# A change to a kernel

A Trainium2 kernel in Tile for eight cores. Each change is traced through the code before it is run; then its result is given, and at the end why.

## The inputs

From the reference program:

~~~python
kernel_name = 'mk_conv_seq_d1_conv_nchw256_3f3193'
~~~

The reference program's inputs, by name, type and shape, before any split over the cores:

~~~text
x: bfloat16 [32, 256, 28, 28]
L0_conv_w_conv1: bfloat16 [256, 256, 4, 3]
L0_conv_w_center: bfloat16 [256, 256, 1, 1]
L0_conv_b_center: bfloat16 [256]
L0_conv_gamma: bfloat16 [256]
L0_conv_beta: bfloat16 [256]
~~~

## The kernel

This version passes the check below. Lines that stand in the diff are not repeated here, as marked.

~~~python
import ml_dtypes
import numpy as np
from concourse import mybir, bass
from concourse.libnrt import PhysicalAddress
from concourse.replica_groups import get_dma_mask_from_physical, logical_to_physical_core_id
BF = mybir.dt.bfloat16
F32 = mybir.dt.float32
ALU = mybir.AluOpType
ACTF = mybir.ActivationFunctionType
ENG = mybir.EngineType
AXX = mybir.AxisListType.X
EPS = 1e-5
NI = 4
HW = 784
def input_shard_spec():
    return {"x": (("core_a", "core_b", "hbm"), None, None, None)}
TAPS = [(-1, 1.0), (1, 1.0), (2, 1.0), (4, 1.0), (5, 1.0), (0, 1 / 2), (3, 1 / 2),
        (7, 1 / 11), (10, 1 / 11), (8, 1 / 11), (11, 1 / 11), (6, 1 / 14), (9, 1 / 14)]
VALID = [(0, 28, 0, 28), (0, 27, 0, 28), (0, 27, 1, 28), (1, 28, 0, 28), (1, 28, 0, 27),
         (0, 28, 0, 27), (0, 28, 1, 28),
# ... lines 21 to 144 stand in the diff
                    return wt[o][bi][:, 2 * (t - a) + ct, c0:c0 + n]
        def add(o_, a_, b_):
            nc.vector.tensor_tensor(o_, a_, b_, ALU.add)
        def rows(t):
# ... lines 149 to 161 stand in the diff
        def pool_image(i):
            X = rows(xc[i][:])
# ... lines 164 to 181 stand in the diff
                dy, dx = SHIFT[t]
                return xc[i][:, ct].rearrange("p (r c) -> p r c", c=28)[:, r0 + dy:r1 + dy, c0 + dx:c1 + dx]
            if t == 5:
                return v2[i][:, ct, r0 + 1:r1 + 1, c0 + 1:c1 + 1]
            if t == 6:
                return v2[i][:, ct, r0:r1, c0 - 1:c1 - 1]
            if t == 8:
                return b32[i][:, ct, r0 - a + 2:r1 - a + 2, 1:29]
            if t == 10:
# ... lines 191 to 242 stand in the diff
                m, e2, var, a, nm, sh = (tot[:, q:q + 1] for q in range(6))
                gamma, beta, bias = (par[:, g, q:q + 1] for q in range(3))
                nc.vector.scalar_tensor_tensor(var, m, m, e2, ALU.mult, ALU.subtract, reverse1=True)
                nc.vector.scalar_tensor_tensor(nm, m, bias, bias, ALU.add, ALU.subtract, reverse1=True)
                nc.vector.tensor_scalar(var, var, 0.0, EPS, ALU.max, ALU.add)
                nc.scalar.activation(var, var, ACTF.Sqrt)
                nc.vector.reciprocal(var, var)
# ... lines 250 to 286 stand in the diff
                for arm in tc.SwitchCoreId([ENG.Pool, ENG.SP], n=128):
# ... lines 288 to 430 stand in the diff
~~~

## The check

Each version is built for the chip and then run in the instruction-level simulator with its race detector on. The run must end, and the outputs must be finite and agree with the reference within bounds. A version can fail by a data race, a semaphore race, a deadlock, NaN or inf, wrong values, a read of memory that it has not written, or a refusal by the build. The simulator fills memory that was never written with NaN and refuses most reads of bytes that still belong to an earlier tile. Tile gives a tile its slot at its first write; tiles of one tag take their slots in the order in which the code first writes them, while other ready work may be reordered; a deadlock over slots is found when the kernel is built.

## Change 1, to the kernel above

~~~diff
--- before.py
+++ after.py
@@ -21,124 +21,125 @@
          (0, 26, 0, 28), (2, 28, 0, 28), (0, 27, 2, 28), (1, 28, 0, 26), (0, 28, 0, 26), (0, 28, 2, 28)]
 SHIFT = [(0, 0), (1, 0), (1, -1), (-1, 0), (-1, 1)]
 WBATCH = [(0, 1), (1, 5), (5, 7), (7, 11), (11, 13)]
-ORDER = [0, 1, 2, 3, 4, 5, 6, 7, 8, 9, 10, 11, 12]
-GROUPS = [(0, 128, 1), (128, 64, 2), (192, 32, 4), (224, 32, 4)]
+L0A, L0B, L1A, L1B = [0, 1, 2, 3, 4], [5, 6], [7, 9, 11], [8, 10, 12]
+ORDER = L0A + L0B + L1A + L1B
+GROUPS = [(0, 64, 2), (64, 64, 2), (128, 64, 2), (192, 32, 4), (224, 32, 4)]
+NEAR, FAR = ((1, 1), (4, 2)), ((2, 2), (6, 2))
 def kernel(tc, ins, outs):
     nc = tc.nc
     x = ins["x"].rearrange("i c h w -> c i (h w)")
-    w1 = ins["L0_conv_w_conv1"]
+    xi = ins["x"].rearrange("i c h w -> i c (h w)")
+    w1 = ins["L0_conv_w_conv1"].rearrange("o c h w -> o c (h w)")
     wc = ins["L0_conv_w_center"]
     out = outs[0].rearrange("i c h w -> i c (h w)")
-    ident_np = np.eye(128, dtype=np.float32)
-    sel_np = np.zeros((128, 3, 128), np.float32)
+    sel_np = np.zeros((128, 2, 128), np.float32)
     p = np.arange(128)
-    for k, (m, wgt) in enumerate([(128, 1 / 8), (64, 1 / 16), (32, 1 / 32)]):
+    for k, (m, wgt) in enumerate([(64, 1 / 16), (32, 1 / 32)]):
         sel_np[:, k, :] = ((p[:, None] % m) == (p[None, :] % m)) * wgt
-    ident_d = nc.inline_tensor(ident_np.astype(ml_dtypes.bfloat16))
-    sel_d = nc.inline_tensor(sel_np.reshape(128, 384))
+    ident_d = nc.inline_tensor(np.eye(128, dtype=np.float32).astype(ml_dtypes.bfloat16))
+    sel_d = nc.inline_tensor(sel_np.reshape(128, 256))
     with (
         tc.sbuf_pool(name="sb", bufs=1) as pool,
-        tc.sbuf_pool(name="rot", bufs=2) as rot,
         tc.psum_pool(name="ps", bufs=1) as pp,
         tc.tile_pool(name="dr", bufs=1, space=bass.MemoryType.DRAM) as dpool,
     ):
         xc = [pool.tile([128, 2, HW], BF, name=f"xc{i}") for i in range(NI)]
         v2 = [pool.tile([128, 2, 29, 28], BF, name=f"v2_{i}") for i in range(NI)]
         S = [[pool.tile([128, 2, VALID[t][1] - VALID[t][0], VALID[t][3] - VALID[t][2]], BF, name=f"s{t}_{i}")
-              for i in range(NI)] for t in (7, 9, 11)]
-        b32 = [pool.tile([128, 2, 33, 32], BF, name=f"b32_{i}") for i in range(NI)]
-        b33 = [pool.tile([128, 2, 30, 32], BF, name=f"b33_{i}") for i in range(NI)]
-        b34 = [pool.tile([128, 2, 31, 32], BF, name=f"b34_{i}") for i in range(NI)]
-        arena = pool.tile([128, 18944], BF, name="arena")
+              for i in range(NI)] for t in L1A]
+        b32 = [pool.tile([128, 2, 33, 30], BF, name=f"b32_{i}") for i in range(NI)]
+        b33 = [pool.tile([128, 2, 30, 30], BF, name=f"b33_{i}") for i in range(NI)]
+        b34 = [pool.tile([128, 2, 31, 30], BF, name=f"b34_{i}") for i in range(NI)]
+        RX, RXD = 7 * 2 * HW, 8 * HW
+        arena = pool.tile([128, RX + RXD + 2], BF, name="arena")
         used = [0]
         def carve(*shape):
             n = int(np.prod(shape))
             v = arena[:, used[0]:used[0] + n]
             used[0] += n
+            assert used[0] <= RX + RXD
             if len(shape) == 3:
                 v = v.rearrange("p (a b c) -> p a b c", a=shape[0], b=shape[1])
             elif len(shape) == 2:
                 v = v.rearrange("p (a b) -> p a b", a=shape[0])
             return v
-        h2s = [carve(2, 36, 32) for k in range(2)]
-        h5s = [carve(2, 36, 32) for k in range(2)]
-        h3 = carve(2, 36, 32)
-        wr = [carve(128, 12) for ct in range(2)]
-        wraw = [wr, wr]
+        h2s = [carve(2, 37, 30) for k in range(2)]
+        h5s = [carve(2, 32, 30) for k in range(2)]
+        h3 = carve(2, 32, 30)
+        wraw = carve(256, 12)
         wcr = carve(2, 256)
-        wt = [[carve(2 * (b - a), 128) for (a, b) in WBATCH],
-              [pool.tile([128, 2 * (b - a), 128], BF, name=f"wt1_{a}")[:] for (a, b) in WBATCH]]
         warm = carve(512)
-        rxA = arena[:, 0:7 * 2 * HW].rearrange("p (s i f) -> p s i f", s=7, i=2)
-        rxD = arena[:, 7 * 2 * HW:7 * 2 * HW + 8 * HW].rearrange("p (s f) -> p s f", s=8)
+        rx = arena[:, 0:RX].rearrange("p (s q f) -> p s q f", s=7, q=2)
+        rxD = arena[:, RX:RX + RXD].rearrange("p (s f) -> p s f", s=8)
+        wt = [[pool.tile([128, 2 * (b - a), 128], BF, name=f"wt{o}_{a}") for (a, b) in WBATCH] for o in range(2)]
+        ident = pool.tile([128, 128], BF, name="ident")
+        sel = pool.tile([128, 2, 128], F32, name="sel")
+        ones8 = pool.tile([8, 1], F32, name="ones8")
+        zero_t = pool.tile([1, 1], F32, name="zero_t")
+        prm = pool.tile([3, 256], BF, name="prm")
+        prmx = pool.tile([3, 5, 128], BF, name="prmx")
+        par = pool.tile([128, 5, 3], F32, name="par")
+        held = [pool.tile([128, 392], F32, name=f"held{k}") for k in range(2)]
+        res = [pool.tile([128, 2, HW], BF, name=f"res{g}") for g in range(3)] + [pool.tile([128, 1, HW], BF, name="res3")]
         resD = pool.tile([128, 8, HW], BF, name="resD")
         mvD = pool.tile([128, 8, 2], F32, name="mvD")
-        ident = pool.tile([128, 128], BF, name="ident")
-        sel = pool.tile([128, 3, 128], F32, name="sel")
-        ones8 = pool.tile([8, 1], F32, name="ones8")
-        zero_t = pool.tile([128, 1], F32, name="zero_t")
-        convA = pool.tile([128, NI, HW], BF, name="convA")
-        prm = pool.tile([3, 256], BF, name="prm")
-        prmx = pool.tile([3, 4, 128], BF, name="prmx")
-        par = pool.tile([128, 4, 3], F32, name="par")
-        ys = [convA, pool.tile([128, 2, HW], BF, name="y1"), pool.tile([128, 1, HW], BF, name="y2")]
-        res = [None, pool.tile([128, 2, HW], BF, name="res1"), pool.tile([128, 1, HW], BF, name="res2"), resD]
-        rs = [pool.tile([8, 256], F32, name=f"rs{g}") for g in range(3)]
-        recvA = dpool.tile([8, 128, 2, HW], BF, name="recvA")
-        recv = [None] + [dpool.tile([8, 128, 4 // GROUPS[g][2], HW], BF, name=f"recv{g}") for g in (1, 2)]
-        fence = dpool.tile([1, 2], F32, name="fence")
-        def load_x(eng, i):
-            eng.dma_start(out=xc[i][:], in_=x[:, i, :].rearrange("(k p) f -> p k f", p=128))
-        nc.sync.dma_start(out=ident[:], in_=nc_const(nc, ident_d))
-        load_x(nc.sync, 0)
-        nc.scalar.dma_start(out=wcr[:], in_=wc.rearrange("(o p) c h w -> p o (c h w)", p=128))
-        w1r = w1.rearrange("o c h w -> o c (h w)")
-        for ct in range(2):
-            nc.sync.dma_start(out=wraw[0][ct], in_=w1r[0:128, ct * 128:ct * 128 + 128, :])
-        for i in range(1, NI):
-            load_x(nc.sync, i)
+        ys = [pool.tile([128, 2, HW], BF, name=f"y{g}") for g in range(2)]
+        ys += [ys[0], pool.tile([128, 1, HW], BF, name="y3")]
+        rs = [pool.tile([8, 256], F32, name=f"rs{g}") for g in range(4)]
+        recv1 = dpool.tile([8, 2, 128, HW], BF, name="recv1")
+        recv3 = dpool.tile([8, 128, HW], BF, name="recv3")
+        def load_x(i):
+            nc.sync.dma_start(out=xc[i][:], in_=x[:, i, :].rearrange("(k p) f -> p k f", p=128))
+        def load_w(a, n):
+            nc.sync.dma_start(out=wraw[a % 128:a % 128 + n], in_=w1[a:a + n])
+        nc.sync.dma_start(out=ident[:], in_=ident_d[:, :])
+        nc.scalar.dma_start(out=wcr, in_=wc.rearrange("(o p) c h w -> p o (c h w)", p=128))
+        load_x(0)
+        load_w(0, 64)
+        load_x(1)
+        load_w(64, 64)
+        load_x(2)
+        load_x(3)
         for i in (2, 3):
             nc.sync.dma_start(out=v2[i][:, :, 0:28, :].rearrange("p k r c -> p k (r c)"),
                               in_=x[:, i, :].rearrange("(k p) f -> p k f", p=128))
         def late_loads():
-            for ct in range(2):
-                nc.sync.dma_start(out=wraw[1][ct], in_=w1r[128:256, ct * 128:ct * 128 + 128, :])
+            load_w(128, 128)
             for k, nm in enumerate(("gamma", "beta", "b_center")):
                 nc.sync.dma_start(out=prm[k:k + 1, :], in_=ins["L0_conv_" + nm].rearrange("(a c) -> a c", a=1))
-            nc.sync.dma_start(out=sel[:].rearrange("p a b -> p (a b)"), in_=nc_const(nc, sel_d))
-            for pr in range(2):
-                nc.sync.dma_start(out=res[1][:, pr, :], in_=ins["x"][2 * pr:2 * pr + 2, 128:192].rearrange("i c h w -> i c (h w)"))
-            for g in (2, 3):
-                c0 = GROUPS[g][0]
-                nc.sync.dma_start(out=res[g][:, 0, :], in_=ins["x"][:, c0:c0 + 32].rearrange("i c h w -> i c (h w)"))
+            nc.sync.dma_start(out=sel[:].rearrange("p a b -> p (a b)"), in_=sel_d[:, :])
+            for g, (c0, n, par_imgs) in enumerate(GROUPS):
+                for q in range(4 // par_imgs):
+                    dst = resD[:, 0, :] if g == 4 else res[g][:, q, :]
+                    nc.sync.dma_start(out=dst, in_=xi[par_imgs * q:par_imgs * (q + 1), c0:c0 + n])
         nc.vector.memset(warm, 0.0)
         nc.vector.memset(ones8[:], 1.0)
         nc.vector.memset(zero_t[:], 0.0)
         for k in range(2):
-            nc.vector.memset(h2s[k], 0.0)
-        nc.vector.memset(h3[:, :, 3:4, 0:30], 0.0)
-        nc.vector.memset(h3[:, :, 32:34, 0:30], 0.0)
-        def borders(i):
-            if i < 2:
-                nc.gpsimd.memset(h5s[i][:, :, 2:4, :], 0.0)
-                nc.gpsimd.memset(h5s[i][:, :, 32:34, :], 0.0)
-                nc.gpsimd.memset(h5s[i][:, :, 4:32, 28:32], 0.0)
-            nc.gpsimd.memset(b32[i][:, :, 0:2, :], 0.0)
-            nc.gpsimd.memset(b32[i][:, :, 31:33, :], 0.0)
-            nc.gpsimd.memset(b32[i][:, :, 2:31, 30:32], 0.0)
-            nc.gpsimd.memset(b33[i][:, :, :, 30:32], 0.0)
-            nc.gpsimd.memset(b34[i][:, :, :, 30:32], 0.0)
-        def prep_weights(o):
-            for bi, (a, b) in enumerate(WBATCH):
-                pt = pp.tile([128, 1024], BF, name="wps", tag="conv", bufs=7)
-                n = 0
+            nc.vector.memset(h2s[k][:, :, 0:4, :], 0.0)
+            nc.vector.memset(h2s[k][:, :, 32:37, :], 0.0)
+            nc.vector.memset(h2s[k][:, :, 4:32, 0:1], 0.0)
+            nc.vector.memset(h5s[k][:, :, 0:2, :], 0.0)
+            nc.vector.memset(h5s[k][:, :, 30:32, :], 0.0)
+            nc.vector.memset(h5s[k][:, :, 2:30, 28:30], 0.0)
+        nc.vector.memset(h3[:, :, 1:2, :], 0.0)
+        nc.vector.memset(h3[:, :, 30:32, :], 0.0)
+        for i in range(NI):
+            nc.vector.memset(b32[i][:, :, 0:2, :], 0.0)
+            nc.vector.memset(b32[i][:, :, 31:33, :], 0.0)
+        def prep_weights(o, p0, n, batches, tag):
+            for bi in batches:
+                a, b = WBATCH[bi]
+                pt = pp.tile([128, 1024], BF, name="wps", tag=tag, bufs=7 if tag == "conv" else 1)
+                k = 0
                 for t in range(a, b):
                     for ct in range(2):
                         bn = TAPS[t][0]
-                        src = wcr[:, o, ct * 128:ct * 128 + 128] if bn < 0 else wraw[o][ct][:, :, bn]
-                        nc.tensor.transpose(pt[:, n * 128:n * 128 + 128], src, ident[:])
-                        n += 1
-                nc.scalar.activation(wt[o][bi].rearrange("p a b -> p (a b)"), pt[:, 0:n * 128], ACTF.Copy, scale=TAPS[a][1])
+                        src = wcr[p0:p0 + n, o, ct * 128:ct * 128 + 128] if bn < 0 else wraw[p0:p0 + n, ct * 128:ct * 128 + 128, bn]
+                        nc.tensor.transpose(pt[:, k * n:k * n + n], src, ident[p0:p0 + n, p0:p0 + n])
+                        k += 1
+                nc.scalar.activation(wt[o][bi][:, :, p0:p0 + n], pt[:, 0:k * n].rearrange("p (a b) -> p a b", b=n),
+                                     ACTF.Copy, scale=TAPS[a][1])
         def wblk(o, t, ct, c0, n):
             for bi, (a, b) in enumerate(WBATCH):
                 if a <= t < b:
@@ -149,13 +150,15 @@
             return t.rearrange("p k (r c) -> p k r c", c=28)
         def flat(t, a, n):
             return t.rearrange("p k r c -> p k (r c)")[:, :, a:a + n]
+        def accumulate(dst, src):
+            nc.gpsimd.dma_start(out=dst, in_=src, accum_op=ALU.add)
         def pair_rows(i):
             src = rows(xc[i][:])
             if i < 2:
                 nc.gpsimd.tensor_tensor(v2[i][:, :, 1:28, :], src[:, :, 0:27, :], src[:, :, 1:28, :], ALU.add)
                 nc.gpsimd.tensor_copy(v2[i][:, :, 0:29:28, :], src[:, :, 0:28:27, :])
             else:
-                nc.gpsimd.dma_start(out=flat(v2[i][:], 28, 756), in_=xc[i][:, :, 0:756], accum_op=ALU.add)
+                accumulate(flat(v2[i][:], 28, 756), xc[i][:, :, 0:756])
                 nc.gpsimd.tensor_copy(v2[i][:, :, 28, :], src[:, :, 27, :])
         def edges(i):
             nc.scalar.activation(h2s[i % 2][:, :, 4:32, 1:30:28], rows(xc[i][:])[:, :, :, 0:28:27], ACTF.Copy)
@@ -164,18 +167,19 @@
             h2, h5 = h2s[i % 2], h5s[i % 2]
             B2, B3, B4 = b32[i], b33[i], b34[i]
             add(h2[:, :, 4:32, 2:29], X[:, :, :, 0:27], X[:, :, :, 1:28])
-            add(h3[:, :, 4:32, 0:28], h2[:, :, 4:32, 0:28], X)
-            nc.vector.tensor_copy(h3[:, :, 4:32, 28:30], h2[:, :, 4:32, 28:30])
-            add(h5[:, :, 4:32, 0:28], h2[:, :, 4:32, 0:28], h3[:, :, 4:32, 2:30])
-            add(B2[:, :, 2:31, 0:30], h3[:, :, 3:32, 0:30], h3[:, :, 4:33, 0:30])
-            nc.gpsimd.tensor_tensor(S[0][i][:], B2[:, :, 5:31, 1:29], h5[:, :, 8:34, 0:28], ALU.add)
-            add(B3[:, :, :, 0:30], B2[:, :, 1:31, 0:30], h3[:, :, 4:34, 0:30])
-            add(B4[:, :, :, 0:30], B2[:, :, 0:31, 0:30], B2[:, :, 2:33, 0:30])
+            add(h3[:, :, 2:30, 0:28], h2[:, :, 4:32, 0:28], X)
+            nc.vector.tensor_copy(h3[:, :, 2:30, 28:30], h2[:, :, 4:32, 28:30])
+            add(h5[:, :, 2:30, 0:28], h2[:, :, 4:32, 0:28], h3[:, :, 2:30, 2:30])
+            add(B2[:, :, 2:31, :], h3[:, :, 1:30, :], h3[:, :, 2:31, :])
+            nc.gpsimd.tensor_tensor(S[0][i][:], B2[:, :, 5:31, 1:29], h5[:, :, 6:32, 0:28], ALU.add)
+            add(B3[:], B2[:, :, 1:31, :], h3[:, :, 2:32, :])
+            add(B4[:], B2[:, :, 0:31, :], B2[:, :, 2:33, :])
             add(S[1][i][:], B3[:, :, 3:30, 0:26], h2[:, :, 8:35, 0:26])
-            add(S[2][i][:], B4[:, :, 3:31, 4:30], h2[:, :, 8:36, 5:31])
-            nc.gpsimd.dma_start(out=flat(B2[:], 2 * 32 + 1, 25 * 32 + 28), in_=flat(h5, 2 * 32, 25 * 32 + 28), accum_op=ALU.add)
-            nc.gpsimd.dma_start(out=flat(B3[:], 4, 26 * 32 + 26), in_=flat(h2, 32 + 5, 26 * 32 + 26), accum_op=ALU.add)
-            nc.gpsimd.dma_start(out=flat(B4[:], 0, 27 * 32 + 26), in_=flat(h2, 0, 27 * 32 + 26), accum_op=ALU.add)
+            late = flat(h2, 8 * 30 + 5, 28 * 30).rearrange("p k (r c) -> p k r c", c=30)[:, :, :, 0:26]
+            add(S[2][i][:], B4[:, :, 3:31, 4:30], late)
+            accumulate(flat(B2[:], 2 * 30 + 1, 25 * 30 + 28), flat(h5, 0, 25 * 30 + 28))
+            accumulate(flat(B3[:], 4, 26 * 30 + 26), flat(h2, 30 + 5, 26 * 30 + 26))
+            accumulate(flat(B4[:], 0, 27 * 30 + 26), flat(h2, 0, 27 * 30 + 26))
         def moving(t, ct, i, r0, r1):
             a, b, c0, c1 = VALID[t]
             if t < 5:
@@ -191,52 +195,58 @@
                 return b33[i][:, ct, r0 - a:r1 - a, 4:30]
             if t == 12:
                 return b34[i][:, ct, r0 - a:r1 - a, 0:26]
-            return S[(t - 7) // 2][i][:, ct, r0 - a:r1 - a, :]
-        def new_tile():
+            return S[L1A.index(t)][i][:, ct, r0 - a:r1 - a, :]
+        def conv_tile():
             return pp.tile([128, 512], F32, name="cps", tag="conv", bufs=7)
-        def conv_taps(ps, g, imgs, h, taps):
+        def stat_tile():
+            return pp.tile([128, 512], F32, name="sps", tag="stat", bufs=1)
+        def conv_taps(ps, g, q, h, taps, js=None):
             c0, n, par_imgs = GROUPS[g]
             for t in taps:
                 a, b, x0, x1 = VALID[t]
                 r0, r1 = max(a, 14 * h), min(b, 14 * h + 14)
                 for ct in range(2):
-                    for j, i in enumerate(imgs):
+                    for j in js or range(par_imgs):
                         o_ = ps[j * n:(j + 1) * n, 0:392].rearrange("p (r c) -> p r c", c=28)[:, r0 - 14 * h:r1 - 14 * h, x0:x1]
-                        kw = {} if n == 128 else dict(tile_position=(0, j * n))
-                        nc.tensor.matmul(o_, lhsT=wblk(c0 // 128, t, ct, c0 % 128, n), rhs=moving(t, ct, i, r0, r1),
-                                         start=(t == 0 and ct == 0), stop=(t == ORDER[-1] and ct == 1), **kw)
-        groups = [list(range(8))]
+                        nc.tensor.matmul(o_, lhsT=wblk(c0 // 128, t, ct, c0 % 128, n), rhs=moving(t, ct, q * par_imgs + j, r0, r1),
+                                         start=(t == ORDER[0] and ct == 0), stop=(t == ORDER[-1] and ct == 1),
+                                         tile_position=(0, j * n))
         with tc.manual_schedule(engines={ENG.PE, ENG.DVE, ENG.Activation, ENG.Pool, ENG.SP}), tc.collective(
-                replica_groups=groups, sems=10,
-                shared_outs=[r[:] for r in rs] + [rxA, rxD, resD[:], mvD[:], recvA[:], recv[1][:], recv[2][:]]) as cc:
-            sem_stats, sem_A, sem_data = cc.sems[0:3], cc.sems[3:5], {1: cc.sems[5], 2: cc.sems[6]}
-            sem_res, sem_mvD, sem_rawD = cc.sems[7:10]
+                replica_groups=[list(range(8))], sems=15,
+                shared_outs=[r[:] for r in rs] + [arena[:, RX + RXD:], resD[:], mvD[:], recv1[:], recv3[:]]) as cc:
+            sem_stats = cc.sems[0:4]
+            sem_data = [cc.sems[4:6], cc.sems[6:8], cc.sems[8:10], cc.sems[10:12]]
+            sem_res, sem_mvD, sem_rawD = cc.sems[12:15]
             def to_rank0(arm, dst, src, sem):
                 r = arm.logical % 8
                 home = PhysicalAddress.from_phys(logical_to_physical_core_id(arm.logical - r))
                 m = get_dma_mask_from_physical(arm.pa.phys, home.phys)
                 cc.remote_dma(dst, src, remote_sem=sem, pid=home.pnc, routing_id=home.rid, dma_engine_mask=m)
-            def arrivals(arm, sem, times, acquire):
+            def arrivals(arm, sem, runs, times, acquire):
                 tot = 0
-                for r in range(1, 8):
-                    m = get_dma_mask_from_physical(logical_to_physical_core_id(arm.logical + r), arm.pa.phys)
-                    tot += bin(m).count("1")
+                for r, n in runs:
+                    for k in range(r, r + n):
+                        m = get_dma_mask_from_physical(logical_to_physical_core_id(arm.logical + k), arm.pa.phys)
+                        tot += bin(m).count("1")
                 cc.wait_inc(sem, times * tot, acquire=acquire)
             def moments(mv, st):
                 nc.vector.bn_aggr(mv, st[:].rearrange("p a b -> p (a b)"))
                 nc.vector.scalar_tensor_tensor(mv[:, 1:2], mv[:, 0:1], mv[:, 0:1], mv[:, 1:2], ALU.mult, ALU.add)
-            def send_stats(g, st):
+            def send_stats(g):
                 mv = pool.tile([128, 2], F32, name=f"mv{g}")
-                moments(mv[:], st)
-                pr = pp.tile([128, 512], F32, name="sps", tag="stat", bufs=1)
-                k = min(g, 2)
+                moments(mv[:], stats[g])
+                pr = stat_tile()
                 for q in range(2):
-                    nc.tensor.matmul(pr[0:1, q * 128:q * 128 + 128], lhsT=mv[:, q:q + 1], rhs=sel[:, k, :], start=True, stop=True)
+                    nc.tensor.matmul(pr[0:1, q * 128:q * 128 + 128], lhsT=mv[:, q:q + 1], rhs=sel[:, g // 3, :], start=True, stop=True)
                 row = pool.tile([1, 256], F32, name=f"row{g}")
                 nc.scalar.activation(row[:], pr[0:1, 0:256], ACTF.Copy)
                 inc = cc.remote_dma_broadcast_einops(rs[g][:], row[:], remote_sem=sem_stats[g], repeat="R p f -> S (R p) f")
                 cc.wait_inc(sem_stats[g], inc, acquire=[rs[g][:]])
-                return row
+            def totals(g):
+                pt = stat_tile()
+                for q in range(2):
+                    nc.tensor.matmul(pt[:, q:q + 1], lhsT=rs[g][:, q * 128:q * 128 + 128], rhs=ones8[:], start=True, stop=True)
+                return pt
             def coefficients(g, pt):
                 tot = pool.tile([128, 8], F32, name=f"tot{g}")
                 nc.vector.tensor_copy(tot[:, 0:2], pt[:, 0:2])
@@ -250,37 +260,6 @@
                 nc.vector.tensor_tensor(a, var, gamma, ALU.mult)
                 nc.vector.scalar_tensor_tensor(sh, nm, a, beta, ALU.mult, ALU.add)
                 return a, sh
-            def totals(g):
-                pt = pp.tile([128, 512], F32, name="sps2", tag="stat", bufs=1)
-                for q in range(2):
-                    nc.tensor.matmul(pt[:, q:q + 1], lhsT=rs[g][:, q * 128:q * 128 + 128], rhs=ones8[:], start=True, stop=True)
-                return pt
-            def epilogue(g, a, sh, k, src, resid):
-                z = rot.tile([128, 392], F32, name="z", bufs=3)
-                nc.vector.scalar_tensor_tensor(z[:], src, a, resid, ALU.mult, ALU.add)
-                dst = ys[g][:].rearrange("p i f -> p (i f)")[:, k * 392:(k + 1) * 392]
-                nc.scalar.activation(dst, z[:], ACTF.Relu, bias=sh)
-            def deliver_A(h):
-                for arm in tc.SwitchCoreId([ENG.Pool, ENG.SP], n=128):
-                    r = arm.logical % 8
-                    if r == 0:
-                        cc.wait_entry_barrier(synchronizes=[])
-                        nc.sync.dma_start(out=out[2 * h:2 * h + 2, 0:128, :].rearrange("i c f -> c i f"),
-                                          in_=convA[:, 2 * h:2 * h + 2, :])
-                        arrivals(arm, sem_A[h], 1, [recvA[:]] if h else [rxA])
-                        if h == 0:
-                            out_A(0)
-                    else:
-                        to_rank0(arm, recvA[r] if h else rxA[:, r - 1], convA[:, 2 * h:2 * h + 2, :], sem_A[h])
-            def out_A(h):
-                for s in range(1, 8):
-                    nc.sync.dma_start(out=out[4 * s + 2 * h:4 * s + 2 * h + 2, 0:128, :].rearrange("i c f -> c i f"),
-                                      in_=recvA[s] if h else rxA[:, s - 1])
-            def out_A_rest(row):
-                for arm in tc.SwitchCoreId([ENG.SP], n=128):
-                    if arm.logical % 8 == 0:
-                        nc.sync.dma_start(out=fence[:], in_=row[:, 0:2])
-                        out_A(1)
             def deliver(g):
                 c0, n, par_imgs = GROUPS[g]
                 nj = 4 // par_imgs
@@ -288,143 +267,165 @@
                     r = arm.logical % 8
                     if r == 0:
                         cc.wait_entry_barrier(synchronizes=[])
-                        for q in range(nj):
-                            nc.sync.dma_start(out=out[par_imgs * q:par_imgs * (q + 1), c0:c0 + n, :], in_=ys[g][:, q, :])
-                        arrivals(arm, sem_data[g], 1, [recv[g][:]])
-                        for q in range(nj):
-                            for i in range(par_imgs):
-                                k = q * par_imgs + i
-                                nc.sync.dma_start(
-                                    out=out[4 + k:32:4, c0:c0 + n, :].rearrange("s c f -> c s f"),
-                                    in_=recv[g][1:8, i * n:(i + 1) * n, q, :].rearrange("s c f -> c s f"))
+                        for i in range(par_imgs):
+                            nc.sync.dma_start(out=out[i:4:par_imgs, c0:c0 + n, :].rearrange("q c f -> c q f"),
+                                              in_=ys[g][i * n:(i + 1) * n, :, :])
+                        for k, runs in enumerate((NEAR, FAR)):
+                            if g == 1:
+                                acq = [recv1[s:s + m] for s, m in runs]
+                            elif g == 3:
+                                acq = [recv3[s:s + m] for s, m in runs]
+                            else:
+                                acq = [rx[:, s - 1:s + m - 1] for s, m in runs]
+                            arrivals(arm, sem_data[g][k], runs, 1, acq)
+                            for s, m in runs:
+                                if g in (1, 3):
+                                    src = recv1[s:s + m].rearrange("s q (i c) f -> c (s q i) f", c=n) if g == 1 else \
+                                        recv3[s:s + m].rearrange("s (i c) f -> c (s i) f", c=n)
+                                    nc.sync.dma_start(out=out[4 * s:4 * (s + m), c0:c0 + n, :].rearrange("m c f -> c m f"), in_=src)
+                                else:
+                                    for i in range(par_imgs):
+                                        nc.sync.dma_start(
+                                            out=out[4 * s + i:4 * (s + m):par_imgs, c0:c0 + n, :].rearrange("m c f -> c m f"),
+                                            in_=rx[i * n:(i + 1) * n, s - 1:s + m - 1].rearrange("c s q f -> c (s q) f"))
                     else:
-                        to_rank0(arm, recv[g][r], ys[g][:], sem_data[g])
+                        dst = recv1[r].rearrange("q p f -> p q f") if g == 1 else recv3[r] if g == 3 else rx[:, r - 1]
+                        far = any(s <= r < s + m for s, m in FAR)
+                        to_rank0(arm, dst, ys[g][:] if nj > 1 else ys[g][:, 0, :], sem_data[g][int(far)])
             def send_to_rank0(*sends):
                 for arm in tc.SwitchCoreId([ENG.Pool], n=128):
                     r = arm.logical % 8
                     if r:
                         for dst, src, sem in sends:
                             to_rank0(arm, dst(r), src, sem)
-            def finish_D(srcs):
-                c0, n, par_imgs = GROUPS[3]
+            def close(g):
+                a, sh = coefficients(g, totals(g))
+                dst = ys[g][:].rearrange("p i f -> p (i f)")
+                resid = res[g][:].rearrange("p i f -> p (i f)")
+                for k, src in enumerate(srcs[g]):
+                    s_ = slice(k * 392, (k + 1) * 392)
+                    nc.vector.scalar_tensor_tensor(src, src, a, resid[:, s_], ALU.mult, ALU.add)
+                    nc.scalar.activation(dst[:, s_], src, ACTF.Relu, bias=sh)
+                deliver(g)
+            def finish_last():
+                c0, n, par_imgs = GROUPS[4]
                 tot = pool.tile([128, 2], F32, name="totD")
-                pt = pp.tile([128, 512], F32, name="sps3", tag="stat", bufs=1)
+                pt = stat_tile()
                 z = [xc[k][:].rearrange("p k f -> p (k f)").bitcast(F32) for k in range(4)]
+                everyone = NEAR + FAR
                 for arm in tc.SwitchCoreId([ENG.Pool, ENG.SP, ENG.DVE, ENG.Activation, ENG.PE], n=128):
                     if arm.logical % 8:
                         continue
                     cc.wait_entry_barrier(synchronizes=[])
-                    arrivals(arm, sem_res, 1, [resD[:, 1:8, :]])
-                    arrivals(arm, sem_mvD, 1, [mvD[:, 1:8, :]])
-                    arrivals(arm, sem_rawD, 2, [rxD[:, 1:8, :]])
+                    arrivals(arm, sem_res, everyone, 1, [resD[:, 1:8, :]])
+                    arrivals(arm, sem_mvD, everyone, 1, [mvD[:, 1:8, :]])
+                    arrivals(arm, sem_rawD, everyone, 2, [rxD[:, 1:8, :]])
                     nc.vector.tensor_reduce(tot[:], mvD[:].rearrange("p r q -> p q r"), AXX, ALU.add)
-                    nc.tensor.matmul(pt[:, 0:2], lhsT=sel[:, 2, :], rhs=tot[:], start=True, stop=True)
-                    a, sh = coefficients(3, pt)
+                    nc.tensor.matmul(pt[:, 0:2], lhsT=sel[:, 1, :], rhs=tot[:], start=True, stop=True)
+                    a, sh = coefficients(4, pt)
                     for s in range(8):
                         nc.vector.scalar_tensor_tensor(z[s % 4], rxD[:, s, :], a, resD[:, s, :], ALU.mult, ALU.add)
                         nc.scalar.activation(rxD[:, s, :], z[s % 4], ACTF.Relu, bias=sh)
                         nc.sync.dma_start(out=out[4 * s:4 * s + 4, c0:c0 + n, :], in_=rxD[:, s, :])
-            wps = pp.tile([128, 512], F32, name="wps0", tag="stat", bufs=1)
-            for _ in range(10):
+            stats = {g: pool.tile([128, 2 * (4 // GROUPS[g][2]), 6], F32, name=f"st{g}") for g in range(5)}
+            srcs = {g: [] for g in range(5)}
+            act0 = pool.tile([1, 1], F32, name="act0")
+            nc.scalar.activation(act0[:], zero_t[:], ACTF.Sqrt)
+            wps = stat_tile()
+            for _ in range(8):
                 nc.tensor.matmul(wps[:], lhsT=warm[:, 0:128], rhs=warm, start=True, stop=True)
-            act0 = pool.tile([1, 1], F32, name="act0")
-            nc.scalar.activation(act0[:], zero_t[0:1, :], ACTF.Sqrt)
-            borders(0)
+            prep_weights(0, 0, 64, [0], "conv")
+            edges(0)
             pair_rows(0)
-            edges(0)
-            prep_weights(0)
-            late_loads()
+            pool_image(0)
+            pair_rows(1)
             edges(1)
-            pair_rows(1)
-            pool_image(0)
+            tiles0, tiles1 = [None] * 4, [None] * 4
+            QH = [(0, 0), (0, 1), (1, 0), (1, 1)]
+            prep_rest = [1, 2, 3, 4]
+            prep_weights(0, 0, 64, prep_rest, "conv")
+            tiles1[0], tiles1[1] = conv_tile(), conv_tile()
+            tiles0 = [conv_tile() for _ in range(4)]
+            tiles1[2] = conv_tile()
+            for k in (0, 1):
+                conv_taps(tiles0[k], 0, *QH[k], L0A)
+            for k in (0, 1):
+                conv_taps(tiles0[k], 0, *QH[k], L0B)
+            prep_weights(0, 64, 64, [0], "stat")
+            for k in (2, 3):
+                conv_taps(tiles0[k], 0, *QH[k], L0A)
+                prep_weights(0, 64, 64, [k - 1], "stat")
             pair_rows(2)
             pair_rows(3)
-            borders(1)
-            L0, L1 = ORDER[:7], ORDER[7:]
-            A = {}
-            for i, h in ((0, 0), (0, 1), (1, 0), (1, 1)):
-                A[i, h] = new_tile()
-                conv_taps(A[i, h], 0, [i], h, L0)
-            prep_weights(1)
-            for i, h in ((2, 0), (2, 1), (3, 0)):
-                A[i, h] = new_tile()
-                conv_taps(A[i, h], 0, [i], h, L0)
+            for k in (2, 3):
+                conv_taps(tiles0[k], 0, *QH[k], L0B)
+                prep_weights(0, 64, 64, [k + 1], "stat")
+            late_loads()
             pool_image(1)
-            borders(2)
             edges(2)
             pool_image(2)
-            borders(3)
             edges(3)
             pool_image(3)
+            for k in (0, 1, 2):
+                conv_taps(tiles1[k], 1, *QH[k], L0A + L0B)
+                prep_weights(1, 0, 128, [[0, 2], [1], [3]][k], "stat")
             for g, (c0, n, reps) in enumerate(GROUPS):
                 for j in range(reps):
                     nc.scalar.activation(prmx[:, g, j * n:(j + 1) * n], prm[:, c0:c0 + n], ACTF.Copy)
-            ppar = pp.tile([128, 512], F32, name="ppar", tag="stat", bufs=1)
-            for g in range(4):
-                nc.tensor.matmul(ppar[:, 3 * g:3 * g + 3], lhsT=prmx[:, g, :], rhs=ident[0:3, 0:3], start=True, stop=True)
-            nc.scalar.activation(par[:].rearrange("p a b -> p (a b)"), ppar[:, 0:12], ACTF.Copy)
-            def finish_A(i, h):
-                conv_taps(A[i, h], 0, [i], h, L1)
-                nc.scalar.activation(convA[:, i, 392 * h:392 * h + 392], A[i, h][:, 0:392], ACTF.Copy)
-            finish_A(0, 0)
-            finish_A(0, 1)
-            A[3, 1] = new_tile()
-            conv_taps(A[3, 1], 0, [3], 1, L0)
-            finish_A(1, 0)
-            finish_A(1, 1)
+            def finish(g, k, ps):
+                nc.vector.bn_stats(stats[g][:, k, :], ps)
+                srcs[g].append(ps)
+            for k in (0, 1):
+                conv_taps(tiles0[k], 0, *QH[k], L1A + L1B)
+                finish(0, k, tiles0[k][:, 0:392])
+                if k == 0:
+                    prep_weights(1, 0, 128, [4], "stat")
+                else:
+                    ppar = stat_tile()
+                    for g in range(5):
+                        nc.tensor.matmul(ppar[:, 3 * g:3 * g + 3], lhsT=prmx[:, g, :], rhs=ident[0:3, 0:3], start=True, stop=True)
+                    nc.scalar.activation(par[:].rearrange("p a b -> p (a b)"), ppar[:, 0:15], ACTF.Copy)
             send_to_rank0((lambda r: resD[:, r, :], resD[:, 0, :], sem_res))
-            stA = pool.tile([128, 8, 6], F32, name="stA")
-            for i in (2, 3):
-                for h in range(2):
-                    finish_A(i, h)
-            for i in range(NI):
-                for h in range(2):
-                    nc.vector.bn_stats(stA[:, 2 * i + h, :], convA[:, i, 392 * h:392 * h + 392])
-            def close(g):
-                a, sh = coefficients(g, totals(g))
-                for k, src in enumerate(srcs[g]):
-                    if g == 0:
-                        i, h = k // 2, k % 2
-                        resid = xc[i][:, 0, 392 * h:392 * h + 392]
+            for k in (0, 1):
+                conv_taps(tiles1[k], 1, *QH[k], L1A + L1B)
+                nc.scalar.activation(held[k][:], tiles1[k][:, 0:392], ACTF.Copy)
+                if k == 0:
+                    for taps in (L1A, L1B):
+                        for m in (2, 3):
+                            conv_taps(tiles0[m], 0, *QH[m], taps)
+                    for m in (2, 3):
+                        finish(0, m, tiles0[m][:, 0:392])
+            send_stats(0)
+            for k in (0, 1):
+                finish(1, k, held[k][:])
+            conv_taps(tiles1[2], 1, *QH[2], L1A + L1B)
+            finish(1, 2, tiles1[2][:, 0:392])
+            tiles1[3] = conv_tile()
+            conv_taps(tiles1[3], 1, *QH[3], ORDER)
+            finish(1, 3, tiles1[3][:, 0:392])
+            close(0)
+            for g in range(2, 5):
+                for k in range(2 * (4 // GROUPS[g][2])):
+                    q, h = k // 2, k % 2
+                    ps = conv_tile()
+                    if k == 0:
+                        conv_taps(ps, g, q, h, ORDER[:4])
+                        if g == 3:
+                            nc.scalar.activation(rx[:, :, 0, 0:1], sel[:, 0, 0:7].unsqueeze(2), ACTF.Copy)
+                        send_stats(g - 1)
+                        conv_taps(ps, g, q, h, ORDER[4:])
+                    elif k == 1:
+                        conv_taps(ps, g, q, h, ORDER[:8])
+                        close(g - 1)
+                        conv_taps(ps, g, q, h, ORDER[8:])
                     else:
-                        resid = res[g][:].rearrange("p i f -> p (i f)")[:, k * 392:(k + 1) * 392]
-                    epilogue(g, a, sh, k, src, resid)
-                    if g == 0 and k % 4 == 3:
-                        deliver_A(k // 4)
-                if g:
-                    deliver(g)
-            srcs = {0: [convA[:, i, 392 * h:392 * h + 392] for i in range(NI) for h in range(2)]}
-            stats = {0: stA}
-            for g in range(1, 4):
-                c0, n, par_imgs = GROUPS[g]
-                nj = 4 // par_imgs
-                srcs[g] = []
-                stats[g] = pool.tile([128, 2 * nj, 6], F32, name=f"st{g}")
-                for k in range(2 * nj):
-                    q, h = k // 2, k % 2
-                    imgs = list(range(q * par_imgs, (q + 1) * par_imgs))
-                    ps = new_tile()
-                    if k == 0:
-                        conv_taps(ps, g, imgs, h, ORDER[:4])
-                        row = send_stats(g - 1, stats[g - 1])
-                        if g == 2:
-                            out_A_rest(row)
-                        conv_taps(ps, g, imgs, h, ORDER[4:])
-                    elif k == 1:
-                        conv_taps(ps, g, imgs, h, ORDER[:8])
-                        close(g - 1)
-                        conv_taps(ps, g, imgs, h, ORDER[8:])
-                    else:
-                        conv_taps(ps, g, imgs, h, ORDER)
-                    nc.vector.bn_stats(stats[g][:, k, :], ps[:, 0:392])
-                    srcs[g].append(ps[:, 0:392])
-                    if g == 3:
+                        conv_taps(ps, g, q, h, ORDER)
+                    finish(g, k, ps[:, 0:392])
+                    if g == 4:
                         if k == 1:
-                            moments(mvD[:, 0, :], stats[3])
+                            moments(mvD[:, 0, :], stats[4])
                             send_to_rank0((lambda r: mvD[:, r, :], mvD[:, 0, :], sem_mvD))
                         piece = slice(392 * k, 392 * k + 392)
                         nc.scalar.activation(rxD[:, 0, piece], ps[:, 0:392], ACTF.Copy)
                         send_to_rank0((lambda r: rxD[:, r, piece], rxD[:, 0, piece], sem_rawD))
-            finish_D(srcs[3])
-def nc_const(nc, t):
-    return t[:, :]
+            finish_last()
~~~

### Trace

1. The diff, hunk by hunk.
 - Tap order: L0A, L0B, L1A, L1B. Five channel groups replace four, and NEAR/FAR rank runs are added.
 - Setup: `b32`, `b33`, `b34`, `h2s`, `h5s`, `h3` go to width 30. `arena`, `rx`, `rxD`, `wt`, `held`, `res`, `ys` and `recv1`/`recv3` are redefined, and loads are reordered.
 - Borders: memsets move from Pool to DVE.
 - `prep_weights`: takes a partition range, batches and a PSUM tag.
 - `pool_image`: new offsets and pitch.
 - `conv_taps`: start/stop by ORDER, column tiles 64 or 32 wide.
 - Collective: 15 semaphores; `shared_outs` names `arena[:, RX + RXD:]`.
 - `deliver`: two arrival waits. `close` works in place. `ys[2]` is `ys[0]`.
 - Main sequence: tags conv (7 slots) and stat (1).

2. Arena. `h2s` is 2·2·37·30 = 4440 elements, `h5s` 3840, `h3` 1920, `wraw` 3072, `wcr` 512, `warm` 512, in all 14296. RX = 10976 and RXD = 6272 give 17248, so the assert holds. The large tiles total about 199 KB (xc 12544, v2 12992, S 34528, b 45120, arena 34500, wt 13312, res/resD 23520, ys 7840, the rest under 16 KB). About 208 KiB is usable, which leaves more than 5 KiB.

3. Is any padded byte unwritten at pitch 30? `h2` rows 0:4 and 32:37 and column 0 are memset. Columns 1 and 29 come from `edges` (`1:30:28`), 2:29 from the add: every column is written. `h3` has rows 1, 30, 31 zeroed and 2:30 filled; row 0 is unwritten, but the reads start at `h3[:, :, 1:30, :]`. `h5` has rows 0:2, 30:32 and columns 28:30 zeroed. `b32` rows 2:31 are filled over all 30 columns.

4. Do the offsets still mean the same? `h3` and `h5` shift up by 2 rows, and so do their readers: S0 reads `h5[6:32]` where it read 8:34, and B3 reads `h3[2:32]` where it read 4:34. For S2, `late` starts at 8·30+5 = 245 and takes 840, ending at 1085 of 1110. Its 26 columns are 5..30, and column 30 is the next row's zeroed column 0, as the old padding was.

5. Accumulating DMAs. B2 from offset 61 takes `h5` from row 0; the surplus positions receive h5 columns 28:30, which are zero. B3 from offset 4 takes h2 from 35; columns 0:4 of later rows receive surplus, but tap 10 reads only `4:30`. B4 spoils columns 26:30, while tap 12 reads `0:26`. S1 and S2 read B3 and B4 earlier in code, so the DMAs carry a dependency on those reads. No element is named twice in one destination.

6. Weights. Batch 3, n = 64: 8·64 = 512 columns; n = 128 gives 1024 bf16, one 2 KiB bank. `ident[64:128, 64:128]` is still an identity and shares the source's partitions. Group 0 reads columns 0:64, group 1 columns 64:128, all prepared before `tiles1` starts. `load_w(128, 128)` overwrites `wraw` after all first-half transposes in code, so its DMA waits for them. The stat bank's transposes use one row tile per PSUM tile, and an ACT read separates consecutive weight batches.

7. Accumulation flags. Tap 0 is first in ORDER and covers all 28×28, so start covers 392 columns. The Trainium skill's PSUM page says `first_mm` clears the bank's bits only in the quadrants written. j blocks of 64 or 32 partitions are disjoint quadrants, so j = 1's start does not clear j = 0's. Stop falls on tap 12, ct 1, last in every split (L1A then L1B).

8. Can conv slots deadlock? Five preparation tiles go first and are freed by their copies. Then `tiles0[0..3]` and `tiles1[0..2]` make seven. `tiles1[3]` needs an eighth; `tiles1[0]` and `[1]` were copied to `held` by ACT earlier, and no later code reads them. So `tiles1[3]` and group 2's first tile take those two. `close(0)` stands before group 2 and frees four. Group 2's first two, plus `tiles1[2]` and `[3]`, make four until `close(1)`; groups 3 and 4 add two each. The engines' orders show no cycle: `edges(2)` waits for image 0's DMAs, and these need DVE and Pool work and `edges(0)`, which stands earlier on ACT.

9. In-place `close`: `src` is PSUM fp32, output the same, `resid` SBUF bf16. That is one PSUM tensor input and a 4-byte write, both legal. `held` is SBUF fp32. `srcs[1]` order is held0, held1, tile2, tile3, matching k = 2q+h.

10. Statistics: 64-channel groups average 2 blocks × 8 cores = 16, and `sel[:, g // 3]` picks 1/16 for g 0..2 and 1/32 for 3; the last group uses `sel[:, 1, :]`. `ppar` copies 15 columns into `par[128, 5, 3]`.

11. Remote writes to `rx` hit rank 0's h2, h5, h3 and part of wraw. What orders them? A peer sends group 0 only after `totals(0)`, which needs rank 0's row. Rank 0's row needs bn_stats of all four tiles0, hence taps 7..12 of every image, hence S and the three accumulating DMAs. The final wraw reads, `prep_weights(1, 0, 128, [4], "stat")`, precede the matmuls of tiles0[2] and [3] on PE. All old readers are finished.

12. Second use of `rx` by group 2: may a peer overwrite rows still being stored? Before `send_stats(2)`, ACT writes `rx[:, :, 0, 0:1]`, all partitions and all seven slots. It overlaps each group 0 store's source, so it waits for them. The row copy follows on ACT, which the Trainium skill calls strict FIFO. Peers reach `close(2)` only with that row. The same chain shows every peer's group 0 send landed before `close(2)` rewrites `ys[0]`.

13. Deliver indices. NEAR is ranks 1, 4, 5; FAR is 2, 3, 6, 7: all seven once, and sender and receiver choose with the same runs. For g = 1, image 4s+2q+i follows from `(s q i)`, with strides that merge. For g = 0 or 2, `out[4s+i:4(s+m):2]` has 2m images, as `(s q)` has. Semaphores 0:4, 4:12 and 12:15 make 15, one per group and run.

14. `shared_outs` no longer names rx and rxD, only two columns of the same tile. Those columns are never read. The lines do not show whether the builder demands the whole range; the arena itself is declared and already written by memsets. `rxD` is written by peers in group 4, long after stats 0 closed the wraw readers.

15. Forecast: no fault follows from the printed lines. The riskiest new access is the peers' second write to `rx`, closed by the ACT write to `rx[:, :, 0, 0:1]` before `send_stats(g - 1)`. What remains uncertain is the partial `shared_outs`. A pass is expected.

Verdict before the run: it passes the check (chance of passing: 71 in 100).

### Result

The version passed the check.

## Why change 1 passed

A near version failed with a data race:

~~~text
concourse.bass_interp.WorkerRaceCondition: Worker process crashed during simulation: 1 (exit code 1)
Worker 1 raised bass_rust.RaceCondition: Multi-core race on arena_136: prior op issued by core 0, current op issued by core 1 (detected on core 0)
WRITE(arena_136) without proper synchronization with prior op WRITE(arena_136) which is core 0 Pool instruction #30, but this WRITE is only synchronized with core 0 Pool instructions through #26.
Prior Instruction I-1867 :  PL Memset wait:S[DMASW0_88]>=32 out=[dt.bfloat16@arena_136_set:[[17250, 128], [1, 10976]]] mode=Const constant=0  update:S[Pool_88]++1 layer=timed_kernel
[cut]
~~~

From that version to this one:

~~~diff
--- before.py
+++ after.py
@@ -412,5 +412,5 @@
                         conv_taps(ps, g, q, h, ORDER[:4])
                         if g == 3:
-                            nc.gpsimd.memset(rx, 0.0)
+                            nc.scalar.activation(rx[:, :, 0, 0:1], sel[:, 0, 0:7].unsqueeze(2), ACTF.Copy)
                         send_stats(g - 1)
                         conv_taps(ps, g, q, h, ORDER[4:])
~~~

The weakest place is the second filling of `rx`. Peers push group 0 there, rank 0 stores it to `out` by DMA, and group 2 sends to the same bytes. A peer's group 2 send follows `close(2)`, which needs rank 0's `row` from `send_stats(2)`. That row must therefore prove that the old stores and arrivals are finished.

`nc.scalar.activation(rx[:, :, 0, 0:1], ...)` touches all seven slots and both partition halves, so it waits for the group 0 arrivals named in `acquire` and for every store reading those slots. The row copy in `send_stats` is also on ScalarE, whose queue the Trainium skill calls strict FIFO. The broadcast reads that row, so it comes after the marker.

The near version differed only by `nc.gpsimd.memset(rx, 0.0)`. The row copy reads nothing the memset writes and runs on another engine, so it does not wait for the memset, and the row could leave before the memset had finished. The message names core 0's Memset, Pool #30, over 10976 elements per partition (7·2·784), against a write by core 1 ordered only through #26. The message does not name that write, but only groups 0 and 2 are sent to `rx`, and the memset, a later write of the buffers in `acquire`, waits for the group 0 arrivals; so it is a group 2 send. The rule comes from the code's dependencies and the message: a marker guards remote writes only if the signal releasing them follows its completion. A chip run is not run.

The trace in hindsight. The forecast was right. Step 12 decided it: the ScalarE write overlaps each group 0 store's source and the row copy follows on the same queue. Step 11 closed the first filling of `rx` by the row of `send_stats(0)`. Its counts recompute: 14296 carved elements, 17248 for RX plus RXD, 1085 of 1110 for `late`, seven conv slots. The result settles for the checker the doubt of step 14, which left the builder's rule open: naming only the two columns `arena[:, RX + RXD:]` in `shared_outs` was accepted here.

To carry over. When remote writes refill a buffer, check that the signal releasing the senders waits until the operation that waited for the old readers has finished, through shared data or, as here, by reading what a later compute instruction on that operation's in-order engine wrote; a marker that merely stands earlier in the code does not suffice.
